# A change to a kernel

A Trainium2 kernel in raw Bass. Each change is traced through the code before it is run; then its result is given, and at the end why.

## The inputs

From the reference program:

~~~python
kernel_name = 'mk_macaron_d1_jaxref_r8_ae3ad2'
~~~

The reference program's inputs, by name, type and shape:

~~~text
L0_attn_x: float32 [4, 1024, 256]
L0_attn_Wq_sem: float32 [128, 256]
L0_attn_Wk_sem: float32 [128, 256]
L0_attn_Wq_geo: float32 [128, 256]
L0_attn_Wk_geo: float32 [128, 256]
L0_attn_Wv: float32 [256, 256]
L0_attn_Wo: float32 [256, 256]
L0_ffn_proj1: float32 [1024, 256]
L0_ffn_proj1_bias: float32 [1024]
L0_ffn_proj2: float32 [256, 1024]
L0_ffn_proj2_bias: float32 [256]
L0_ffn_gate_w: float32 [256, 8]
~~~

## The kernel

This version passes the check below. Parts that the changes do not touch are left out, as marked.

~~~python
from contextlib import ExitStack
import numpy as np
import concourse.bass as bass
from concourse import mybir
F32 = mybir.dt.float32
F32R = mybir.dt.float32r
BF16 = mybir.dt.bfloat16
ALU = mybir.AluOpType
ACT = mybir.ActivationFunctionType
AX = mybir.AxisListType
P = 128
B, S, D, HID, H = 4, 1024, 256, 1024, 16
DQ, DV = 16, 16
CH = 512
NCH = B * S // CH
CPB = S // CH
TT = CH // P
KT = D // P
MT = HID // P
GH = 4
HG = H // GH
NG = B * HG
QT = S // P
NPART = 3
Q_BLOCKS = (0, 0, 1, 1, 0, 2)
K_BLOCKS = (0, 1, 0, 1, 2, 0)
NB = len(Q_BLOCKS)
ROWS = NB * DQ
ROWS_M = ROWS + NPART
VW = 32
EPS = 1e-5
SCALE = 0.25
NEG = -3.0e38
RING = 3
PASSES = ((0, 0), (1, 0), (0, 1))
UNITS = [(c, j) for c in range(2) for j in range(4 * (c + 1))]
NU = len(UNITS)
def unit_span(c, j):
    q0 = max(CH * c, P * j)
    return q0, CH * (c + 1) - q0
DIAG = [u for u, (c, j) in enumerate(UNITS) if unit_span(c, j)[0] == P * j]
def score_items():
    items = []
    for i in range(QT):
        for part, k0 in enumerate(range(0, P * (i + 1), CH)):
            w = min(CH, P * (i + 1) - k0)
            per = min(GH, CH // w)
            items += [(i, part, tuple(range(h, h + per)), k0, w) for h in range(0, GH, per)]
    return items
ITEMS = score_items()
NI = len(ITEMS)
FIRST_HALF = sum(i < 4 for i, *_ in ITEMS)
STREAM = [("T1", 0)] + [("S", k) for k in range(FIRST_HALF + 4)] + [("T0", 0)] \
    + [("S", k) for k in range(FIRST_HALF + 4, NI)]
NS = len(STREAM)
def wait(eng, sem, value):
    if not isinstance(value, int) or value > 0:
        eng.wait_ge(sem, value)
def hold(eng, sem, value, passed):
    if not isinstance(value, int) or value > 0:
        eng.wait_ge(sem, value)
        eng.sem_inc(passed, 1)
def macaron(nc, x, w1t, w2t, wqkt, wvt, wot, b1, b2, cos, sin, out):
    ctx = ExitStack()
    with ctx:
# ... lines 66 to 73 stand in the diff
        w1 = sb(ctx, "w1", [P, 2, KT, HID], F32R)
        w2 = sb(ctx, "w2", [P, 2, MT, D], F32R)
        wo = sb(ctx, "wo", [P, 2, KT, D], F32R)
        b1_sb = sb(ctx, "b1_sb", [P, MT])
        hb2 = sb(ctx, "hb2", [P, D])
        ident = sb(ctx, "ident", [P, P])
        neg_half = sb(ctx, "neg_half", [P, TT])
        with ExitStack() as actx:
            wqk = sb(actx, "wqk", [P, 2, KT, 4 * P], F32R)
            wv = sb(actx, "wv", [P, 2, KT, D], F32R)
            cos_sb = sb(actx, "cos_sb", [P, S])
            sin_sb = sb(actx, "sin_sb", [P, S])
            weights = [(w1t, w1, KT, HID), (w2t, w2, MT, D), (wqkt, wqk, KT, 4 * P), (wvt, wv, KT, D),
                       (wot, wo, KT, D)]
            with ExitStack() as c:
                stage = [sb(c, f"stage{n}", [P, kt, w]) for n, (_, _, kt, w) in enumerate(weights)]
                w_loaded = [c.enter_context(nc.semaphore(f"w_loaded{n}")) for n in range(len(weights))]
                small_loaded = c.enter_context(nc.semaphore("small_loaded"))
                w_hi, w_lo = (c.enter_context(nc.semaphore(n)) for n in ("w_hi", "w_lo"))
                consts = c.enter_context(nc.semaphore("consts"))
                hb2_ready = c.enter_context(nc.semaphore("hb2_ready"))
                block = c.enter_context(nc.Block())
                @block.sync
                def _(sp):
                    for n, (src, _, kt, _) in enumerate(weights):
                        sp.dma_start(stage[n][:], src.rearrange("(k p) n -> p k n", p=P)).then_inc(w_loaded[n], 16)
                    sp.dma_start(b1_sb[:], b1).then_inc(small_loaded, 16)
                    sp.dma_start(hb2[:], b2.partition_broadcast(P)).then_inc(small_loaded, 16)
                    sp.dma_start(cos_sb[:], cos).then_inc(small_loaded, 16)
                    sp.dma_start(sin_sb[:], sin).then_inc(small_loaded, 16)
                    sp.wait_ge(small_loaded, 64)
                @block.scalar
                def _(act):
                    for n, (_, dst, _, _) in enumerate(weights):
                        act.wait_ge(w_loaded[n], 16)
                        nc.scalar.activation(dst[:, 0], stage[n][:], ACT.Copy).then_inc(w_hi, 1)
                    act.wait_ge(small_loaded, 64)
                    nc.scalar.activation(hb2[:], hb2[:], ACT.Copy, scale=0.5).then_inc(hb2_ready, 1)
                @block.vector
                def _(dve):
                    for n, (_, dst, _, _) in enumerate(weights):
                        dve.wait_ge(w_hi, n + 1)
                        nc.vector.tensor_tensor(dst[:, 1], stage[n][:], dst[:, 0].bitcast(F32),
                                                ALU.subtract).then_inc(w_lo, 1)
                @block.gpsimd
                def _(pool):
                    nc.gpsimd.memset(ident[:], 0.0).then_inc(consts, 1)
                    nc.gpsimd.memset(neg_half[:], -0.5).then_inc(consts, 1)
                    pool.wait_ge(consts, 2)
# ... lines 123 to 131 stand in the diff
    for n, (pw, pa) in enumerate(PASSES):
        last = nc.tensor.matmul(out, w(pw), acts(pa), start=(k == 0 and n == 0),
# ... lines 134 to 140 stand in the diff
    stats = sb(ctx, "stats", [P, 2, TT, 6])
    mv = sb(ctx, "mv", [P, 2, TT, 2])
    ve = sb(ctx, "ve", [P, 2, TT])
    rstd = sb(ctx, "rstd", [P, 2, TT])
    xn = [sb(ctx, f"xn{n}", [P, TT, D]) for n in range(2)]
    xt = [sb(ctx, f"xt{n}", [P, 2, KT, CH], F32R) for n in range(2)]
    NGB = 4
    g = sb(ctx, "g", [P, NGB, CH])
    h = sb(ctx, "h", [P, 2, MT, CH], F32R)
    rot = sb(ctx, "rot", [P, CH])
    res = sb(ctx, "res", [P, 2, CH])
    parts = sb(ctx, "parts", [P, 2, NPART, CH], BF16)
    hid_ps = ps(ctx, "hid_ps", [P, 2, CH])
    y_ps = ps(ctx, "y_ps", [P, 2, CH])
    tr_ps = ps(ctx, "tr_ps", [P, KT, CH])
    qkv_ps = ps(ctx, "qkv_ps", [P, 2, CH])
    x_loaded = sem("x_loaded")
    stats_done = [sem(f"stats_done{n}") for n in range(2)]
    mean_ready = [sem(f"mean_ready{n}") for n in range(2)]
    ve_ready = [sem(f"ve_ready{n}") for n in range(2)]
    rstd_ready = [sem(f"rstd_ready{n}") for n in range(2)]
    xn_ready = [sem(f"xn_ready{n}") for n in range(2)]
    xt_ps_ready = [sem(f"xt_ps_ready{n}") for n in range(2)]
    xt_hi = [sem(f"xt_hi{n}") for n in range(2)]
    xt_lo = [sem(f"xt_lo{n}") for n in range(2)]
    xb_ready, hid_done, gelu_done, h_hi, h_lo = (sem(n) for n in ("xb_ready", "hid_done", "gelu_done", "h_hi", "h_lo"))
    y_done, x1_ready = sem("y_done"), sem("x1_ready")
# ... lines 168 to 174 stand in the diff
    @block.sync
    def _(sp):
        def load(t):
            wait(sp, xn_ready[0], TT * t)
            wait(sp, xb_ready, TT * t)
# ... lines 180 to 195 stand in the diff
        load(1)
        with sp.Fori(1, NCH - 1) as t:
            load(t + 1)
            store(t - 1)
        store(NCH - 2)
        store(NCH - 1)
        for n in range(2):
            sp.wait_ge(stored[n], 2 * PER_STORE * (2 * NCH + 1))
    @block.gpsimd
    def _(pool):
        def rstd_of(n, t):
            hold(pool, mean_ready[n], TT * (t + 1), pool_passed)
            nc.gpsimd.tensor_scalar(ve[:, n], mv[:, n, :, 1], EPS, None, ALU.add).then_inc(ve_ready[n], 1)
            pool.wait_ge(ve_ready[n], t + 1)
            nc.gpsimd.tensor_tensor(rstd[:, n], ve[:, n], neg_half[:], ALU.pow).then_inc(rstd_ready[n], 1)
        def residual_base(t):
            pool.wait_ge(x_loaded, 16 * (t + 1))
            wait(pool, x1_ready, TT * t)
            for a in range(TT):
                nc.gpsimd.tensor_tensor(xb[:, a], x_in[:, a], hb2[:], ALU.add).then_inc(xb_ready, 1)
        rstd_of(0, 0)
        residual_base(0)
        rstd_of(0, 1)
        rstd_of(1, 0)
        residual_base(1)
        with pool.Fori(1, NCH - 1) as t:
            rstd_of(0, t + 1)
            rstd_of(1, t)
            residual_base(t + 1)
        rstd_of(1, NCH - 1)
    @block.scalar
    def _(act):
        def hidden(t, m):
            act.wait_ge(hid_done, MT * t + m + 1)
            wait(act, h_lo, MT * t + m + 1 - NGB)
            nc.scalar.activation(g[:, m % NGB], hid_ps[:, m % 2], ACT.Gelu, bias=b1_sb[:, m:m + 1]).then_inc(gelu_done, 1)
        def upper(t, m):
            act.wait_ge(gelu_done, MT * t + m + 1)
            nc.scalar.activation(h[:, 0, m], g[:, m % NGB], ACT.Copy).then_inc(h_hi, 1)
        def gelus(t, ms):
            for m in ms:
                hidden(t, m)
                if m > ms[0]:
                    upper(t, m - 1)
            upper(t, ms[-1])
        def xt_upper(n, t):
            for k in range(KT):
                act.wait_ge(xt_ps_ready[n], KT * t + k + 1)
                nc.scalar.activation(xt[n][:, 0, k], tr_ps[:, k], ACT.Copy).then_inc(xt_hi[n], 1)
        def qkv_parts(s):
            for i in range(4):
                act.wait_ge(stored[i % 2], 2 * PER_STORE * (2 * s + i // 2 + 1))
                if i % 2 == 0:
                    act.wait_ge(qkv_done, 6 * s + i + 1)
                    src = qkv_ps[:, i % 2]
                else:
                    act.wait_ge(rope_step, 8 * s + 4 * (i // 2) + 4)
                    src = rot[:]
                nc.scalar.activation(parts[:, i % 2, 0], src, ACT.Copy).then_inc(part0, 1)
                act.wait_ge(res_ready, 4 * s + i + 1)
                nc.scalar.activation(parts[:, i % 2, 1], res[:, i % 2], ACT.Copy).then_inc(part1, 1)
            for n in range(2):
                act.wait_ge(qkv_done, 6 * s + 5 + n)
                dst = v_all[:, bass.ds(s // CPB, 1), :, bass.ds(s % CPB, 1), 2 * n:2 * n + 2, :]
                nc.scalar.activation(dst.rearrange("p o g e a c -> p (o g) (e a) c"),
                                     qkv_ps[:, n].rearrange("p (a g c) -> p g a c", a=2, g=HG),
                                     ACT.Copy).then_inc(v_evac, 1)
        def body(t, first=False, last=False):
            gelus(t, range(0, MT // 2))
            if not first:
                xt_upper(1, t - 1)
            gelus(t, range(MT // 2, MT))
            if not last:
                xt_upper(0, t + 1)
            if not first:
                qkv_parts(t - 1)
        act.sem_inc(v_evac, 2)
        xt_upper(0, 0)
        body(0, first=True)
        with act.Fori(1, NCH - 1) as t:
# ... lines 276 to 280 left out
    def _(dve):
        def src_of(n, t, a):
            return x_in[:, a] if n == 0 else x1[:, bass.ds(TT * t + a, 1), :].rearrange("p o d -> p (o d)")
# ... lines 284 to 294 left out
        def ln_apply(n, t):
            dve.wait_ge(rstd_ready[n], t + 1)
            wait(dve, xt_ps_ready[n], KT * t)
# ... lines 298 to 310 left out
        def part_two(s, i):
            dve.wait_ge(part1, 4 * s + i + 1)
            nc.vector.tensor_tensor(parts[:, i % 2, 2], res[:, i % 2], parts[:, i % 2, 1],
                                    ALU.subtract).then_inc(part2, 1)
        def qkv_parts(s):
            for i in range(4):
                if i % 2:
                    dve.wait_ge(qkv_done, 6 * s + i + 1)
                    at = bass.ds((s % CPB) * CH, CH)
# ... lines 320 to 323 left out
                    nc.vector.tensor_tensor(res[0:64, 1], qkv_ps[64:128, 1], sin_sb[64:128, at], ALU.mult).then_inc(rope_step, 1)
                    nc.vector.tensor_tensor(res[64:128, 1], qkv_ps[0:64, 1], sin_sb[0:64, at], ALU.mult).then_inc(rope_step, 1)
# ... lines 326 to 328 left out
                src = rot[:] if i % 2 else qkv_ps[:, 0]
                nc.vector.tensor_tensor(res[:, i % 2], src, parts[:, i % 2, 0], ALU.subtract).then_inc(res_ready, 1)
# ... lines 331 to 334 left out
        def residual(t):
            dve.wait_ge(xb_ready, TT * (t + 1))
            for a in range(TT):
                dve.wait_ge(y_done, TT * t + 2 * (a // 2) + 2)
                nc.vector.scalar_tensor_tensor(
                    x1[:, bass.ds(TT * t + a, 1), :].rearrange("p o d -> p (o d)"),
                    y_ps[:, a // 2, (a % 2) * D:(a % 2 + 1) * D], 0.5, xb[:, a], ALU.mult,
                    ALU.add).then_inc(x1_ready, 1)
        def body(t, first=False, last=False):
            h_lower(t, range(0, MT // 2))
            if not last:
                ln_stats(0, t + 1)
            if not first:
                xt_lower(1, t - 1)
            if not last:
                ln_apply(0, t + 1)
            h_lower(t, range(MT // 2, MT))
            if not last:
                xt_lower(0, t + 1)
            if not first:
                qkv_parts(t - 1)
            residual(t)
            ln_stats(1, t)
            ln_apply(1, t)
        ln_stats(0, 0)
        ln_apply(0, 0)
        xt_lower(0, 0)
        body(0, first=True)
        with dve.Fori(1, NCH - 1) as t:
            body(t)
        body(NCH - 1, last=True)
        xt_lower(1, NCH - 1)
        qkv_parts(NCH - 1)
    @block.tensor
    def _(pe):
        def transposes(n, t):
            pe.wait_ge(xn_ready[n], TT * (t + 1))
            if n == 0:
                wait(pe, xt_lo[1], KT * (t - 1))
            else:
                wait(pe, xt_lo[0], KT * (t + 2) if not isinstance(t, int) else KT * min(t + 2, NCH))
            for k in range(KT):
                for a in range(TT):
                    last = nc.tensor.transpose(tr_ps[:, k, P * a:P * (a + 1)], xn[n][:, a, P * k:P * (k + 1)], ident[:])
                last.then_inc(xt_ps_ready[n], 1)
        def ffn_up(t, ms):
            pe.wait_ge(xt_lo[0], KT * (t + 1))
            for m in ms:
                wait(pe, gelu_done, MT * t + m - 1)
                for k in range(KT):
                    last = mm3(nc, hid_ps[:, m % 2], lambda p: w1[:, p, k, P * m:P * (m + 1)],
                               lambda p: xt[0][:, p, k], None, k, KT)
                last.then_inc(hid_done, 1)
        def ffn_down(t):
            pe.wait_ge(h_lo, MT * (t + 1))
            wait(pe, x1_ready, TT * t)
            for a in range(TT):
                for k in range(MT):
                    last = mm3(nc, y_ps[:, a // 2, (a % 2) * D:(a % 2 + 1) * D],
                               lambda p: h[:, p, k, P * a:P * (a + 1)], lambda p: w2[:, p, k], None, k, MT)
                last.then_inc(y_done, 1)
        def qkv(s):
            pe.wait_ge(xt_lo[1], KT * (s + 1))
            for m in range(4):
                if m < 2:
                    pe.wait_ge(v_evac, 2 * s + m + 1)
                else:
                    pe.wait_ge(res_ready, 4 * s + m - 1)
                for k in range(KT):
                    last = mm3(nc, qkv_ps[:, m % 2], lambda p: wqk[:, p, k, P * m:P * (m + 1)],
                               lambda p: xt[1][:, p, k], None, k, KT)
                last.then_inc(qkv_done, 1)
            for n in range(2):
                pe.wait_ge(res_ready, 4 * s + 3 + n)
                for a in range(2):
                    for k in range(KT):
                        tile = 2 * n + a
                        last = mm3(nc, qkv_ps[:, n, a * D:(a + 1) * D],
                                   lambda p: xt[1][:, p, k, P * tile:P * (tile + 1)],
                                   lambda p: wv[:, p, k], None, k, KT)
                last.then_inc(qkv_done, 1)
        def body(t, first=False, last=False):
            ffn_up(t, range(0, MT // 2))
            if not first:
                transposes(1, t - 1)
            ffn_up(t, range(MT // 2, MT))
            if not last:
                transposes(0, t + 1)
            if not first:
                qkv(t - 1)
            ffn_down(t)
        transposes(0, 0)
        body(0, first=True)
        with pe.Fori(1, NCH - 1) as t:
            body(t)
# ... lines 430 to 436 stand in the diff
    va = [sb(ctx, f"va{n}", [P, QT, GH, VW]) for n in range(RING)]
    probs = [sb(ctx, f"probs{n}", [P, GH, CH]) for n in range(RING)]
    ident_bf = sb(ctx, "ident_bf", [P, P], BF16)
    mask_bf = sb(ctx, "mask_bf", [P, P], BF16)
    mask_t_bf = sb(ctx, "mask_t_bf", [P, P], BF16)
    nmax = [sb(ctx, f"nmax{n}", [P, GH, 4]) for n in range(2)]
    pmax = sb(ctx, "pmax", [P, GH, 4, 2])
    n_row = [sb(ctx, f"n_row{n}", [GH * 4, P]) for n in range(2)]
    n_res = [sb(ctx, f"n_res{n}", [GH * 4, P]) for n in range(2)]
    n_part = [sb(ctx, f"n_part{n}", [GH * 4, NPART, P], BF16) for n in range(2)]
    o_sb = [sb(ctx, f"o_sb{n}", [P, CH]) for n in range(2)]
    st_ps = [ps(ctx, f"st_ps{n}", [P, 2, CH]) for n in range(2)]
    s_ps = ps(ctx, "s_ps", [P, 2, CH])
    pv_ps = ps(ctx, "pv_ps", [P, 2, CH])
    loaded = [sem(f"stack_loaded{n}") for n in range(RING)]
    consts, ones_rows, va_ready = sem("b_consts"), sem("ones_rows"), sem("va_ready")
    s_done, max_done, nmax1_ready = sem("s_done"), sem("max_done"), sem("nmax1_ready")
    nt_done, n_row_ready, split_step = sem("nt_done"), sem("n_row_ready"), sem("split_step")
    m_rows = [sem(f"m_rows{n}") for n in range(2)]
# ... lines 456 to 513 stand in the diff
        nc.gpsimd.memset(mask_bf[:], 0.0).then_inc(consts, 1)
        nc.gpsimd.memset(mask_t_bf[:], 0.0).then_inc(consts, 1)
        for r in range(RING):
            nc.gpsimd.memset(va[r][:, :, :, DV:VW], 1.0).then_inc(consts, 1)
        pool.wait_ge(consts, 3)
        nc.gpsimd.affine_select(out=mask_t_bf[:], in_=mask_t_bf[:], compare_op=ALU.is_ge, fill=NEG, base=0,
                                pattern=[[1, P]], channel_multiplier=-1).then_inc(consts, 1)
        nc.gpsimd.affine_select(out=ident_bf[:], in_=ident_bf[:], compare_op=ALU.not_equal, fill=1.0, base=0,
                                pattern=[[-1, P]], channel_multiplier=1).then_inc(consts, 1)
        nc.gpsimd.affine_select(out=mask_bf[:], in_=mask_bf[:], compare_op=ALU.is_ge, fill=NEG, base=0,
                                pattern=[[-1, P]], channel_multiplier=1).then_inc(consts, 1)
        def values(g, r):
            nc.gpsimd.tensor_copy(va[r][:, :, :, 0:DV],
                                  v_v[:, bass.ds(g, 1), :, :].rearrange("p o j (h d) -> p (o j) h d", h=GH)
                                  ).then_inc(va_ready, 1)
        def split(half, g):
            k = 2 * g + half
            hold(pool, n_row_ready, k + 1, pool_passed)
            nc.gpsimd.tensor_copy(n_part[half][:, 0], n_row[half][:]).then_inc(split_step, 1)
            pool.wait_ge(split_step, 4 * k + 1)
            nc.gpsimd.tensor_tensor(n_res[half][:], n_row[half][:], n_part[half][:, 0], ALU.subtract).then_inc(split_step, 1)
            hold(pool, split_step, 4 * k + 2, pool_passed)
# ... lines 536 to 544 stand in the diff
        split(0, 0)
        groups(pool, body)
    @block.vector
    def _(dve):
        for r in range(RING):
            nc.vector.memset(k_st[r][ROWS:ROWS_M], 1.0).then_inc(ones_rows, 1)
        def maxima(g, k):
            i, part, heads, _, w = ITEMS[k]
            dve.wait_ge(s_done, NI * g + k + 1)
            slot = (1 + STREAM[1:].index(("S", k))) % 2
            src = s_ps[:, slot, 0:w * len(heads)].rearrange("p (h k) -> p h k", k=w)
            h0, h1 = heads[0], heads[-1] + 1
            if i < 4:
                nc.vector.tensor_reduce(nmax[0][:, h0:h1, i], src, axis=AX.X, op=ALU.max, negate=True).then_inc(max_done, 1)
            else:
                nc.vector.tensor_reduce(pmax[:, h0:h1, i - 4, part], src, axis=AX.X, op=ALU.max).then_inc(max_done, 1)
        def all_maxima(g):
            for k in range(NI):
# ... lines 563 to 570 stand in the diff
    @block.scalar
    def _(act):
        def row(half, g):
            k = 2 * g + half
            x = STREAM.index((f"T{half}", 0))
            act.wait_ge(nt_done, k + 1)
            nc.scalar.activation(n_row[half][:], s_ps[0:GH * 4, x % 2, 0:P], ACT.Copy).then_inc(n_row_ready, 1)
        def exps(g, u):
            _, w = unit_span(*UNITS[u])
# ... lines 580 to 605 stand in the diff
    def _(pe):
        def slot_free(g, x):
            y = x - 2
            g, y = (g, y) if y >= 0 else (g - 1, y + NS)
            kind, k = STREAM[y]
            if isinstance(g, int) and (g < 0 or (g == 0 and y == 0)):
                return
            if kind == "S":
                pe.wait_ge(max_done, NI * g + k + 1)
            elif kind == "T0":
                pe.wait_ge(n_row_ready, 2 * g + 1)
            else:
                pe.wait_ge(n_row_ready, 2 * (g - 1) + 2)
        def stream(g, x, r):
            kind, k = STREAM[x]
            slot_free(g, x)
            if kind == "S":
                _, _, heads, k0, w = ITEMS[k]
                i = ITEMS[k][0]
                for n, hd in enumerate(heads):
                    o = s_ps[:, x % 2, n * w:(n + 1) * w]
                    diagonal = k0 + w == P * (i + 1)
                    last = nc.tensor.matmul(o, q_st[r][0:ROWS, i // 4, hd, P * (i % 4):P * (i % 4 + 1)],
                                            k_st[r][0:ROWS, hd, k0:k0 + w], start=True, stop=not diagonal)
                    if diagonal:
                        last = nc.tensor.matmul(o[:, w - P:w], ident_bf[:], mask_bf[:], start=False, stop=True)
                last.then_inc(s_done, 1)
                return
            if kind == "T0":
                pe.wait_ge(max_done, NI * g + FIRST_HALF)
            else:
# ... lines 637 to 663 stand in the diff
                last = nc.tensor.matmul(pv_ps[VW * hd:VW * (hd + 1), c, q0 - CH * c:q0 - CH * c + w],
# ... lines 665 to 686 stand in the diff
T_UNIT = {n: next(u for u in range(NU) if u * NS // NU <= STREAM.index((f"T{n}", 0)) < (u + 1) * NS // NU)
          for n in range(2)}
def phase_c(nc, ctx, sb, ps, x1, w1, w2, wo, b1_sb, hb2, ident, neg_half, o_d, out):
    sem = lambda name: ctx.enter_context(nc.semaphore(name))
    num = sb(ctx, "num", [P, KT, CH])
    den = sb(ctx, "den", [P, KT, CH])
    rden = sb(ctx, "rden", [P, KT, CH])
    att = sb(ctx, "att", [P, KT, CH])
    att_p = sb(ctx, "att_p", [P, 2, KT, CH], F32R)
    xb = sb(ctx, "c_xb", [P, TT, D])
    stats = sb(ctx, "c_stats", [P, TT, 6])
    mv = sb(ctx, "c_mv", [P, TT, 2])
    ve = sb(ctx, "c_ve", [P, TT])
    rstd = sb(ctx, "c_rstd", [P, TT])
    xn = sb(ctx, "c_xn", [P, TT, D])
    xt = sb(ctx, "c_xt", [P, 2, KT, CH], F32R)
    NGB = 4
    g = sb(ctx, "c_g", [P, NGB, CH])
    h = sb(ctx, "c_h", [P, 2, MT, CH], F32R)
    y = sb(ctx, "c_y", [P, TT, D])
    hid_ps = ps(ctx, "c_hid_ps", [P, 2, CH])
    y_ps = ps(ctx, "c_y_ps", [P, 2, CH])
    tr_ps = ps(ctx, "c_tr_ps", [P, KT, CH])
    wo_ps = ps(ctx, "c_wo_ps", [P, 2, CH])
    o_loaded, rden_ready, att_ready, att_hi, att_lo, wo_done, x2_ready = (
        sem(n) for n in ("o_loaded", "rden_ready", "att_ready", "att_hi", "att_lo", "wo_done", "x2_ready"))
    stats_done, mean_ready, ve_ready, rstd_ready, xn_ready = (
        sem(n) for n in ("c_stats_done", "c_mean_ready", "c_ve_ready", "c_rstd_ready", "c_xn_ready"))
    xt_ps_ready, xt_hi, xt_lo, xb_ready = (sem(n) for n in ("c_xt_ps_ready", "c_xt_hi", "c_xt_lo", "c_xb_ready"))
    hid_done, gelu_done, h_hi, h_lo = (sem(n) for n in ("c_hid_done", "c_gelu_done", "c_h_hi", "c_h_lo"))
    y_done, y_ready, y_stored = sem("c_y_done"), sem("c_y_ready"), sem("c_y_stored")
    dve_passed, pool_passed = sem("c_dve_passed"), sem("c_pool_passed")
    o_v = o_d.rearrange("(b k e s r) q -> b k s e r q", b=B, k=KT, s=2, r=DV)
    out_v = out.rearrange("(n a p) d -> n p a d", a=TT, p=P)
    block = ctx.enter_context(nc.Block())
    @block.sync
    def _(sp):
        def load(t):
            wait(sp, att_ready, t)
            for k in range(KT):
                for s, dst in ((0, num), (1, den)):
                    src = o_v[bass.ds(t // CPB, 1), k, s, :, :, bass.ds((t % CPB) * CH, CH)]
                    sp.dma_start(dst[:, k, :], src.rearrange("o e r q -> (o e) r q")).then_inc(o_loaded, 16)
        def store(t):
            sp.wait_ge(y_ready, TT * (t + 1))
            sp.dma_start(out_v[bass.ds(t, 1)].rearrange("o p a d -> (o p) a d"), y[:]).then_inc(y_stored, 16)
        load(0)
        load(1)
        load(2)
        store(0)
        with sp.Fori(1, NCH - 2) as t:
            load(t + 2)
            store(t)
        store(NCH - 2)
        store(NCH - 1)
        sp.wait_ge(y_stored, 16 * NCH)
    @block.gpsimd
    def _(pool):
        def norm(t):
            hold(pool, mean_ready, TT * (t + 1), pool_passed)
            nc.gpsimd.tensor_scalar(ve[:], mv[:, :, 1], EPS, None, ALU.add).then_inc(ve_ready, 1)
            pool.wait_ge(ve_ready, t + 1)
            nc.gpsimd.tensor_tensor(rstd[:], ve[:], neg_half[:], ALU.pow).then_inc(rstd_ready, 1)
        def residual_base(t):
            wait(pool, y_ready, TT * t)
            for a in range(TT):
                nc.gpsimd.tensor_tensor(xb[:, a], x1[:, bass.ds(TT * t + a, 1), :].rearrange("p o d -> p (o d)"),
                                        hb2[:], ALU.add).then_inc(xb_ready, 1)
        norm(0)
        residual_base(0)
        norm(1)
        residual_base(1)
        with pool.Fori(1, NCH - 1) as t:
            norm(t + 1)
            residual_base(t + 1)
    @block.scalar
    def _(act):
        def hidden(t, m):
            act.wait_ge(hid_done, MT * t + m + 1)
            wait(act, h_lo, MT * t + m + 1 - NGB)
# ... lines 767 to 780 left out
        def att_upper(t):
            act.wait_ge(att_ready, t + 1)
            wait(act, wo_done, TT * t)
            nc.scalar.activation(att_p[:, 0], att[:], ACT.Copy).then_inc(att_hi, 1)
        def body(t, nxt=True, second=True):
            gelus(t, range(MT // 2))
            gelus(t, range(MT // 2, MT))
            if nxt:
                xt_upper(t + 1)
            if second:
                att_upper(t + 2)
# ... lines 792 to 795 left out
        with act.Fori(1, NCH - 2) as t:
            body(t)
        body(NCH - 2, second=False)
        body(NCH - 1, nxt=False, second=False)
    @block.vector
    def _(dve):
        def x1_tile(t, a):
            return x1[:, bass.ds(TT * t + a, 1), :].rearrange("p o d -> p (o d)")
        def attention_rows(t):
            dve.wait_ge(o_loaded, 64 * (t + 1))
            wait(dve, att_lo, t)
# ... lines 807 to 817 left out
        def layernorm(t):
# ... lines 819 to 826 left out
            wait(dve, xt_ps_ready, KT * t)
# ... lines 828 to 840 left out
        def residual(t):
            dve.wait_ge(xb_ready, TT * (t + 1))
            wait(dve, y_stored, 16 * t)
# ... lines 844 to 847 left out
        def body(t, nxt=True, second=True):
            h_lower(t, range(MT // 2))
            if nxt:
                residual_attention(t + 1)
                layernorm(t + 1)
            h_lower(t, range(MT // 2, MT))
            if nxt:
                xt_lower(t + 1)
            if second:
                attention_rows(t + 2)
                att_lower(t + 2)
            residual(t)
# ... lines 860 to 867 left out
        with dve.Fori(1, NCH - 2) as t:
            body(t)
        body(NCH - 2, second=False)
        body(NCH - 1, nxt=False, second=False)
    @block.tensor
    def _(pe):
        def project(t):
            pe.wait_ge(att_lo, t + 1)
            wait(pe, x2_ready, TT * t)
# ... lines 877 to 881 left out
        def transposes(t):
            pe.wait_ge(xn_ready, TT * (t + 1))
            for k in range(KT):
                for a in range(TT):
                    last = nc.tensor.transpose(tr_ps[:, k, P * a:P * (a + 1)], xn[:, a, P * k:P * (k + 1)], ident[:])
                last.then_inc(xt_ps_ready, 1)
        def ffn_up(t, ms):
            pe.wait_ge(xt_lo, KT * (t + 1))
            for m in ms:
                wait(pe, gelu_done, MT * t + m - 1)
# ... lines 892 to 895 left out
        def ffn_down(t):
            pe.wait_ge(h_lo, MT * (t + 1))
            wait(pe, y_ready, TT * t)
# ... lines 899 to 903 left out
        def body(t, nxt=True):
            ffn_up(t, range(MT // 2))
            if nxt:
                project(t + 1)
            ffn_up(t, range(MT // 2, MT))
            if nxt:
                transposes(t + 1)
            ffn_down(t)
# ... lines 912 to 914 left out
        with pe.Fori(1, NCH - 1) as t:
            body(t)
        body(NCH - 1, nxt=False)
def rope_tables():
    inv_freq = (np.float32(1.0) / np.float32(10000.0) ** (np.arange(0, 8, 2, dtype=np.float32) / np.float32(8)))
    ang = np.arange(S, dtype=np.float32)[None, :] * inv_freq.astype(np.float32)[:, None]
    rows = np.arange(P) % 4
    sign = np.where(np.arange(P) < P // 2, 1.0, -1.0).astype(np.float32)
    return np.cos(ang)[rows], np.sin(ang)[rows] * sign[:, None]
def kernel(**inputs):
# ... lines 925 to 927 left out
    def rows(w):
        return w.reshape(H, 2, 4, D).transpose(1, 0, 2, 3).reshape(P, D)
    wqk = np.concatenate([rows(a[n]) for n in ("attn_Wq_sem", "attn_Wq_geo", "attn_Wk_sem", "attn_Wk_geo")])
    cos, sin = rope_tables()
    arrays = {
        "x": a["attn_x"].reshape(B * S, D),
# ... lines 934 to 939 left out
    args = [nc.dram_tensor(k, v.shape, mybir.dt.from_np(v.dtype), kind="ExternalInput").ap() for k, v in arrays.items()]
    args.append(nc.dram_tensor("out_0", (B * S, D), F32, kind="ExternalOutput").ap())
    macaron(nc, *args)
    r = run_bass_kernel_spmd(nc, [arrays], core_ids=[0])
    return r.results[0]["out_0"].reshape(B, S, D)
~~~

## The check

Each version is built for the chip and then run in the instruction-level simulator with its race detector on. The run must end, and the outputs must be finite and agree with the reference within bounds. A version can fail by a data race, a semaphore race, a deadlock, NaN or inf, wrong values, a read of memory that it has not written, or a refusal by the build. The simulator fills memory that was never written with NaN and refuses most reads of bytes that still belong to an earlier tile. The race detector takes semaphore waits and drains, with what follows from them, as order. Queue order serves between TensorE's matmuls and transposes, except in the row-tile case below; on another engine it does not order a compute instruction's write after an earlier compute instruction's read, whatever the distance. It also counts as data races, when nothing orders them, two engines on one PSUM bank and 32-partition quadrant, reads included; two matmuls from different row tiles of one tiling mode into one bank and quadrant; and two Pool instructions in which different Q7 cores both read or both write the same 16 partitions, the cores being counted from each operand's start partition. A wait on an engine's compute instruction covers its earlier compute instructions. Most reads of SBUF or PSUM bytes last written under another tensor's name are refused, padding included.

## Change 1, to the kernel above

~~~diff
--- before.py
+++ after.py
@@ -66,8 +66,8 @@
         sem = lambda name: ctx.enter_context(nc.semaphore(name))
         sb = lambda c, name, shape, dt=F32: c.enter_context(nc.sbuf_tensor(name, shape, dt))
         ps = lambda c, name, shape, dt=F32: c.enter_context(nc.psum_tensor(name, shape, dt))
-        q_stack_d = nc.dram_tensor("q_stack_d", (B, H, ROWS, S), BF16).ap()
-        k_stack_d = nc.dram_tensor("k_stack_d", (B, H, ROWS, S), BF16).ap()
+        q_parts_d = nc.dram_tensor("q_parts_d", (B, NPART, H * DQ, S), BF16).ap()
+        k_parts_d = nc.dram_tensor("k_parts_d", (B, NPART, H * DQ, S), BF16).ap()
         o_d = nc.dram_tensor("o_d", (NG * GH * VW, S), F32).ap()
         x1 = sb(ctx, "x1", [P, NCH * TT, D])
         v_all = sb(ctx, "v_all", [P, B, HG, CPB, TT, GH * DV])
@@ -123,9 +123,9 @@
                     nc.gpsimd.affine_select(out=ident[:], in_=ident[:], compare_op=ALU.not_equal, fill=1.0,
                                             base=0, pattern=[[-1, P]], channel_multiplier=1).then_inc(consts, 1)
             phase_a(nc, actx, sb, ps, x, x1, v_all, w1, w2, wqk, wv, b1_sb, hb2, ident, neg_half, cos_sb,
-                    sin_sb, q_stack_d, k_stack_d)
+                    sin_sb, q_parts_d, k_parts_d)
         with ExitStack() as bctx:
-            phase_b(nc, bctx, sb, ps, v_all, ident, q_stack_d, k_stack_d, o_d)
+            phase_b(nc, bctx, sb, ps, v_all, ident, q_parts_d, k_parts_d, o_d)
         with ExitStack() as cctx:
             phase_c(nc, cctx, sb, ps, x1, w1, w2, wo, b1_sb, hb2, ident, neg_half, o_d, out)
 def mm3(nc, out, w, acts, w_last, k, nk):
@@ -134,7 +134,7 @@
                                 stop=(k == nk - 1 and n == len(PASSES) - 1))
     return last
 def phase_a(nc, ctx, sb, ps, x, x1, v_all, w1, w2, wqk, wv, b1_sb, hb2, ident, neg_half, cos_sb, sin_sb,
-            q_stack_d, k_stack_d):
+            q_parts_d, k_parts_d):
     sem = lambda name: ctx.enter_context(nc.semaphore(name))
     x_in = sb(ctx, "x_in", [P, TT, D])
     xb = sb(ctx, "xb", [P, TT, D])
@@ -168,7 +168,7 @@
     qkv_done, v_evac, rope_step = sem("qkv_done"), sem("v_evac"), sem("rope_step")
     part0, res_ready, part1, part2 = (sem(n) for n in ("part0", "res_ready", "part1", "part2"))
     stored = [sem(f"stored{n}") for n in range(2)]
-    PER_STORE = 16 * NB
+    PER_STORE = 16
     dve_passed, pool_passed = sem("a_dve_passed"), sem("a_pool_passed")
     block = ctx.enter_context(nc.Block())
     x_v = x.rearrange("(n a p) d -> n p a d", a=TT, p=P)
@@ -180,16 +180,12 @@
             sp.dma_start(x_in[:], x_v[bass.ds(t, 1)].rearrange("o p a d -> (o p) a d")).then_inc(x_loaded, 16)
         def store(s):
             for i in range(4):
-                dst, blocks = ((q_stack_d, Q_BLOCKS), (k_stack_d, K_BLOCKS))[i // 2]
-                half = i % 2
+                dst = (q_parts_d, k_parts_d)[i // 2].rearrange("b n (c j) q -> b j c n q", j=4)
                 sp.wait_ge(part2, 4 * s + i + 1)
-                for blk, part in enumerate(blocks):
-                    for jj in range(2):
-                        row = blk * DQ + (2 * half + jj) * 4
-                        d = dst[bass.ds(s // CPB, 1), :, row:row + 4, bass.ds((s % CPB) * CH, CH)]
-                        i_ = sp.dma_start(d.rearrange("o h d q -> (o h) d q"),
-                                          parts[64 * jj:64 * jj + 64, i % 2, part, :])
-                        i_.then_inc(stored[i % 2], 16)
+                for jj in range(2):
+                    d = dst[bass.ds(s // CPB, 1), 2 * (i % 2) + jj, :, :, bass.ds((s % CPB) * CH, CH)]
+                    sp.dma_start(d.rearrange("o c n q -> (o c) n q"),
+                                 parts[64 * jj:64 * jj + 64, i % 2]).then_inc(stored[i % 2], 16)
         sp.sem_inc(stored[0], 2 * PER_STORE)
         sp.sem_inc(stored[1], 2 * PER_STORE)
         load(0)
@@ -430,7 +426,7 @@
         body(NCH - 1, last=True)
         transposes(1, NCH - 1)
         qkv(NCH - 1)
-def phase_b(nc, ctx, sb, ps, v_all, ident, q_stack_d, k_stack_d, o_d):
+def phase_b(nc, ctx, sb, ps, v_all, ident, q_parts_d, k_parts_d, o_d):
     sem = lambda name: ctx.enter_context(nc.semaphore(name))
     q_st = [sb(ctx, f"q_st{n}", [P, 2, GH, CH], BF16) for n in range(RING)]
     k_st = [sb(ctx, f"k_st{n}", [P, GH, S], BF16) for n in range(RING)]
@@ -456,58 +452,56 @@
     st_done, exp_done, pv_done = (sem(n) for n in ("st_done", "exp_done", "pv_done"))
     o_ready, pool_passed = sem("o_ready"), sem("b_pool_passed")
     o_stored = [sem(f"o_stored{n}") for n in range(2)]
-    EXP0, PV0, O0, OS0 = 2, RING, 2, 16
     NCONST = 6 + RING
-    qs_v = q_stack_d.rearrange("b (e h) r q -> (b e) r h q", h=GH)
-    ks_v = k_stack_d.rearrange("b (e h) r q -> (b e) r h q", h=GH)
+    PER_LOAD = 16 * 3 * NB
+    qs_v = q_parts_d.rearrange("b n (e h r) q -> b n e r h q", h=GH, r=DQ)
+    ks_v = k_parts_d.rearrange("b n (e h r) q -> b n e r h q", h=GH, r=DQ)
     o_v = o_d.rearrange("(g p) q -> g p q", p=P)
     v_v = v_all[:].rearrange("p b g c a w -> p (b g) (c a) w")
     block = ctx.enter_context(nc.Block())
     def groups(eng, body):
-        with eng.Fori(0, (NG - 1) // RING) as i:
-            for r in range(RING):
-                body(RING * i + r, i, r)
-        body(NG - 1, (NG - 1) // RING, (NG - 1) % RING, last=True)
+        body(0, 0)
+        with eng.Fori(0, (NG - 1) // RING - 1) as i:
+            for r in range(1, RING + 1):
+                body(RING * i + r, r % RING)
+        for g in range(NG - RING, NG):
+            body(g, g % RING)
+    def is_last(g):
+        return isinstance(g, int) and g == NG - 1
     @block.sync
     def _(sp):
         def load(g, r):
-            for half in range(2):
-                src = qs_v[bass.ds(g, 1), :, :, CH * half:CH * (half + 1)]
-                sp.dma_start(q_st[r][0:ROWS, half], src.rearrange("o r h q -> (o r) h q")).then_inc(loaded[r], 16)
-            sp.dma_start(k_st[r][0:ROWS], ks_v[bass.ds(g, 1)].rearrange("o r h q -> (o r) h q")).then_inc(loaded[r], 16)
+            for n in range(NB):
+                rows = slice(DQ * n, DQ * (n + 1))
+                src = ks_v[bass.ds(g // HG, 1), K_BLOCKS[n], bass.ds(g % HG, 1)]
+                sp.dma_start(k_st[r][rows], src.rearrange("o e r h q -> (o e r) h q")).then_inc(loaded[r], 16)
+                for half in range(2):
+                    src = qs_v[bass.ds(g // HG, 1), Q_BLOCKS[n], bass.ds(g % HG, 1), :, :, CH * half:CH * (half + 1)]
+                    sp.dma_start(q_st[r][rows, half], src.rearrange("o e r h q -> (o e r) h q")).then_inc(loaded[r], 16)
         def max_rows(half, g, r):
             sp.wait_ge(split_step, 4 * (2 * g + half) + 4)
             for part in range(NPART):
                 sp.dma_start(q_st[r][ROWS + part:ROWS + part + 1, half].rearrange("p h q -> p (h q)"),
                              n_part[half][:, part, :]).then_inc(m_rows[half], 16)
         def store(c, g):
-            sp.wait_ge(o_ready, O0 + 2 * g + c + 1)
+            sp.wait_ge(o_ready, 2 * g + c + 1)
             sp.dma_start(o_v[bass.ds(g, 1), :, CH * c:CH * (c + 1)].rearrange("o p q -> (o p) q"),
                          o_sb[c][:]).then_inc(o_stored[c], 16)
-        def body(g, i, r, last=False, load_next=True):
-            if not last and load_next:
+        def body(g, r):
+            max_rows(1, g, r)
+            if not isinstance(g, int) or g + 2 < NG:
                 sp.wait_ge(st_done, 2 * NU * g + 1)
                 load(g + 2, (r + 2) % RING)
-            max_rows(1, g, r)
-            if not last:
+            if not isinstance(g, int) or g + 1 < NG:
                 max_rows(0, g + 1, (r + 1) % RING)
             store(0, g)
             store(1, g)
-        for c in range(2):
-            sp.sem_inc(o_stored[c], OS0)
         load(0, 0)
         load(1, 1)
         max_rows(0, 0, 0)
-        n = (NG - 1) // RING
-        with sp.Fori(0, n - 1) as i:
-            for r in range(RING):
-                body(RING * i + r, i, r)
-        for r in range(RING):
-            g = RING * (n - 1) + r
-            body(g, n - 1, r, load_next=g + 2 < NG)
-        body(NG - 1, n, (NG - 1) % RING, last=True)
+        groups(sp, body)
         for c in range(2):
-            sp.wait_ge(o_stored[c], OS0 + 16 * NG)
+            sp.wait_ge(o_stored[c], 16 * NG)
     @block.gpsimd
     def _(pool):
         nc.gpsimd.memset(ident_bf[:], 0.0).then_inc(consts, 1)
@@ -536,9 +530,9 @@
             nc.gpsimd.tensor_copy(n_part[half][:, 1], n_res[half][:]).then_inc(split_step, 1)
             pool.wait_ge(split_step, 4 * k + 3)
             nc.gpsimd.tensor_tensor(n_part[half][:, 2], n_res[half][:], n_part[half][:, 1], ALU.subtract).then_inc(split_step, 1)
-        def body(g, i, r, last=False):
+        def body(g, r):
             split(1, g)
-            if not last:
+            if not is_last(g):
                 values(g + 1, (r + 1) % RING)
                 split(0, g + 1)
         values(0, 0)
@@ -563,8 +557,8 @@
                 maxima(g, k)
             dve.wait_ge(max_done, NI * (g + 1))
             nc.vector.tensor_reduce(nmax[1][:], pmax[:], axis=AX.X, op=ALU.max, negate=True).then_inc(nmax1_ready, 1)
-        def body(g, i, r, last=False):
-            if not last:
+        def body(g, r):
+            if not is_last(g):
                 all_maxima(g + 1)
         all_maxima(0)
         groups(dve, body)
@@ -580,26 +574,27 @@
             for hp in range(2):
                 act.wait_ge(st_done, 2 * (NU * g + u) + hp + 1)
                 if hp == 0:
-                    act.wait_ge(pv_done, PV0 + NU * g + u - RING + 1)
+                    wait(act, pv_done, NU * g + u - RING + 1)
                 nc.scalar.activation(probs[u % RING][:, 2 * hp:2 * hp + 2, 0:w], st_ps[hp][:, :, 0:w], ACT.Exp,
                                      scale=SCALE).then_inc(exp_done, 1)
         def evacuate(c, g):
             last_unit = 3 if c == 0 else NU - 1
-            act.wait_ge(pv_done, PV0 + NU * g + last_unit + 1)
-            act.wait_ge(o_stored[c], OS0 + 16 * g)
+            act.wait_ge(pv_done, NU * g + last_unit + 1)
+            wait(act, o_stored[c], 16 * g)
             nc.scalar.activation(o_sb[c][:], pv_ps[:, c], ACT.Copy).then_inc(o_ready, 1)
-        def body(g, i, r, last=False):
+        def body(g, r):
             for u in range(NU):
                 exps(g, u)
                 if u == T_UNIT[1]:
                     row(1, g)
-                if u == T_UNIT[0] and not last:
+                if u == T_UNIT[0] and not is_last(g):
                     row(0, g + 1)
                 if u == 5:
                     evacuate(0, g)
-            evacuate(1, g)
-        act.sem_inc(exp_done, EXP0)
-        act.sem_inc(o_ready, O0)
+                if u == 1 and not (isinstance(g, int) and g == 0):
+                    evacuate(1, g - 1)
+            if is_last(g):
+                evacuate(1, g)
         row(0, 0)
         groups(act, body)
     @block.tensor
@@ -637,27 +632,26 @@
                 pe.wait_ge(nmax1_ready, g)
             nc.tensor.matmul(s_ps[0:GH * 4, x % 2, 0:P], nmax[int(kind[1])][:].rearrange("p h t -> p (h t)"),
                              ident[:], start=True, stop=True).then_inc(nt_done, 1)
-        def scores(g, u, r):
+        def scores(g, u, hp, r):
             c, j = UNITS[u]
             q0, w = unit_span(c, j)
-            if (c, j) in ((0, 0), (1, 0)):
+            if j == 0 and hp == 0:
                 pe.wait_ge(m_rows[c], 16 * NPART * (g + 1))
-            for hp in range(2):
-                pe.wait_ge(exp_done, EXP0 + 2 * (NU * g + u) + hp - 1)
-                for n in range(2):
-                    hd = 2 * hp + n
-                    last = nc.tensor.matmul(st_ps[hp][:, n, 0:w], k_st[r][0:ROWS_M, hd, P * j:P * (j + 1)],
-                                            q_st[r][0:ROWS_M, c, hd, q0 - CH * c:q0 - CH * c + w],
-                                            start=True, stop=u not in DIAG)
-                    if u in DIAG:
-                        last = nc.tensor.matmul(st_ps[hp][:, n, 0:P], ident_bf[:], mask_t_bf[:], start=False, stop=True)
-                last.then_inc(st_done, 1)
+            wait(pe, exp_done, 2 * (NU * g + u) + hp - 1)
+            for n in range(2):
+                hd = 2 * hp + n
+                last = nc.tensor.matmul(st_ps[hp][:, n, 0:w], k_st[r][0:ROWS_M, hd, P * j:P * (j + 1)],
+                                        q_st[r][0:ROWS_M, c, hd, q0 - CH * c:q0 - CH * c + w],
+                                        start=True, stop=u not in DIAG)
+                if u in DIAG:
+                    last = nc.tensor.matmul(st_ps[hp][:, n, 0:P], ident_bf[:], mask_t_bf[:], start=False, stop=True)
+            last.then_inc(st_done, 1)
         def sums(g, u, r):
             c, j = UNITS[u]
             q0, w = unit_span(c, j)
-            pe.wait_ge(exp_done, EXP0 + 2 * (NU * g + u) + 2)
+            pe.wait_ge(exp_done, 2 * (NU * g + u) + 2)
             if j == 0:
-                pe.wait_ge(o_ready, O0 + 2 * g + c - 1)
+                wait(pe, o_ready, 2 * g + c - 1)
                 if c == 0:
                     pe.wait_ge(va_ready, g + 1)
             for hd in range(GH):
@@ -665,22 +659,30 @@
                                         va[r][:, j, hd, :], probs[u % RING][:, hd, 0:w],
                                         start=j == 0, stop=j == 4 * (c + 1) - 1)
             last.then_inc(pv_done, 1)
-        def body(g, i, r, last=False):
+        def body(g, r):
             nxt = (r + 1) % RING
+            def stream_step(u, n):
+                run = range(u * NS // NU, (u + 1) * NS // NU)
+                for x in run[n:n + 1] if n < 2 else run[2:]:
+                    if x == 1 and not is_last(g):
+                        pe.wait_ge(loaded[nxt], PER_LOAD * ((g + 1) // RING + 1))
+                    if not is_last(g) or x == 0:
+                        stream(g + 1, x, nxt)
             for u in range(NU):
-                scores(g, u, r)
-                for x in range(u * NS // NU, (u + 1) * NS // NU):
-                    if x == 1 and not last:
-                        pe.wait_ge(loaded[nxt], 48 * (i + (r + 1) // RING + 1))
-                    if not last or x == 0:
-                        stream(g + 1, x, nxt)
+                scores(g, u, 0, r)
+                stream_step(u, 0)
+                scores(g, u, 1, r)
+                stream_step(u, 1)
                 if u:
                     sums(g, u - 1, r)
-            sums(g, NU - 1, r)
-        pe.sem_inc(pv_done, PV0)
+                elif not (isinstance(g, int) and g == 0):
+                    sums(g - 1, NU - 1, (r - 1) % RING)
+                stream_step(u, 2)
+            if is_last(g):
+                sums(g, NU - 1, r)
         pe.wait_ge(consts, NCONST)
         pe.wait_ge(ones_rows, RING)
-        pe.wait_ge(loaded[0], 48)
+        pe.wait_ge(loaded[0], PER_LOAD)
         for x in range(1, NS):
             stream(0, x, 0)
         groups(pe, body)
~~~

### Trace

1. Hunks, in order.
 - DRAM scratch becomes `q_parts_d`/`k_parts_d`, shape (4, 3, 256, 1024), and is renamed through the calls.
 - `PER_STORE` goes from 96 to 16. The phase A `store` issues 2 DMAs per i.
 - Phase B drops the offsets EXP0, PV0, O0 and OS0, adds `PER_LOAD`, and replaces the `groups` walk.
 - SP: 18 loads per group; `max_rows(1, g)` moves ahead of the load.
 - Pool and DVE: new body signatures.
 - ACT: `evacuate(1, g-1)` moves to u == 1 of the next group.
 - PE: `scores` is split by hp, stream steps are interleaved, and `sums(g-1, NU-1)` moves into the next body.

2. Phase A layout. Weight rows put partition 64·jj + 4·h + d on the projections. The view `"b n (c j) q -> b j c n q"` stores c = 4h+d with j = 2·(i%2)+jj at row 4c+j = 16h + 4d + j. The old order inside a head was 4j+d. Does the permutation break the score? Q and K take the same one (`i // 2` only picks the tensor), and the contraction runs over all 16 rows, so it does not. Source `parts[64*jj:64*jj+64, i % 2]` is [64, 3, 512] and the destination is (1·64, 3, 512), so the shapes match. All 4 j, 64 c, 3 n, 2 column halves and 4 batches are written.

3. Phase A counts. Each store i adds 2·16 = 32 to `stored[i%2]`, starting from 32. ACT waits for 32·(2s + i//2 + 1), which is the start value plus all earlier stores of that slot. The final wait is 32·17 = 32 + 16·32. `part2` is raised by DVE after `part1`, so all three parts exist when the DMA is issued. The next store on a slot can start only after ACT has waited for the full previous count, so no partial DMA counts mix.

4. Load shapes. `"b n (e h r) q"` with h=4, r=16 gives head 4e+h; `g // HG` and `g % HG` give batch and e. The K source is (1·1·16, 4, 1024) into `k_st[r][rows]`, [16, 4, 1024]. The Q source is (16, 4, 512) into `q_st[r][rows, half]`. Six blocks fill rows 0–95; rows 96–98 still come from `ones_rows` and `max_rows`. Increments are 6·3·16 = 288 = `PER_LOAD`.

5. Loop walk. NG = 16. `body(0, 0)`, then i = 0..3 with r = 1..3 gives g = 1..12, then 13, 14, 15. The ring is r % 3 = g % 3. SP loads g+2 for g ≤ 13, so groups 0..15 are each loaded once. PE's `PER_LOAD * ((g + 1) // RING + 1)`: g=0 waits 288 on slot 1; g=2 waits 576 on slot 0; g=14 waits 1728 on slot 0, its sixth load. These match.

6. Ring reuse. `load(g + 2)` overwrites the slot of g-1 after `sp.wait_ge(st_done, 2 * NU * g + 1)`, the first score matmul of g. PE issues every score of g-1 earlier, and its S items earlier still. A wait on an engine's compute instruction covers its earlier compute instructions, so the reads are finished.

7. Stream numbers. NI = 1+2+4+4+5+6+8+8 = 38, FIRST_HALF = 11, NS = 40, NU = 12, T0 at index 16. Runs are 0–2, 3–5, 6–9, 10–12, 13–15, 16–19 and so on. Hence T_UNIT[1] = 0 and T_UNIT[0] = 5. `run[0:1]`, `run[1:2]`, `run[2:]` cover each run once, in order.

8. Can PE wait on ACT for something behind itself? x=2 waits for `row(1, g)`, which follows `exps(g, 0)`; both scores of u=0 precede x=2, and T1 is x=0. x=18 waits for `row(0, g+1)`, after `exps(g, 5)`; x=18 lies in step 2, after both scores of u=5. `exps(g, 5)` needs 12g+3 sums, that is through (g, 2), already issued. No cycle.

9. Probs and st_ps without offsets. `exps` u waits for 12g+u-2 sums, so unit u-3 has been consumed; g=0, u≤2 skips. The delayed `sums(g-1, 11)` runs in body g at u=0, before `exps(g, 2)` needs 12g. `scores` waits for 2(12g+u)+hp-1, exactly the exp of (u-1, hp), which frees `st_ps[hp]`. The delayed sum uses `(r - 1) % RING` for `va` and 11 % 3 = 2 for `probs`, both right.

10. Does Pool overwrite `va` too soon? `values(g+1)` reuses the slot of g-2. Pool has by then waited on `n_row_ready` 2g+2, thus on T1 in PE body g. `sums(g-2, 11)` ran in body g-1, earlier on PE. The extra delay of one body stays inside the three slots.

11. `pv_ps`: bank c=0 or c=1. `evacuate(1, g-1)` reads bank 1 after pv_done 12g; `sums(g, 0..3)` write bank 0. `sums(g, 4)` waits for o_ready 2g, which is that evacuation. `sums(g, 0)` waits for 2g-1, `evacuate(0, g-1)`. The ACT order is evacuate(1, g-1) at u=1 and then (0, g) at u=5, so the o_ready counts stay in order. The Trainium skill's PSUM page makes same bank and quadrant access by two engines a collision; here no such pair is unordered.

12. SP order against the delayed evacuation. SP in body g-1 ends with `store(1, g-1)`, which needs ACT at u=1 of group g. Reaching that needs `max_rows(0, g)` and `load(g+1)`, both issued earlier in SP's body g-1. It does not need `max_rows(1, g)`, required only at u=4. So SP gets on to `max_rows(1, g)` in time. Start: `max_rows(0, 0)` feeds scores(0, 0), `exps(0, 0)` and `row(1, 0)` lead to `max_rows(1, 0)`, then `load(2)`. End: `sums(15, 11)` and `evacuate(1, 15)` are called under `is_last`, and 16·16 stores meet the final wait.

13. Shared counters and small buffers. `n_part[1]` and `n_row[1]` are rewritten only after T1(g), which follows scores(g-1, 4) and its wait on `m_rows[1]`. The half 0 case follows scores(g, 0) likewise. The skill's DMA page warns about two transfers sharing one semaphore; each `loaded`, `m_rows` and `o_stored` batch has been waited in full before the next batch on it starts.

14. Register-valued waits. `evacuate(1, g-1)` at g=1 waits for `o_stored[1]` ≥ 0, true at once and correct, since `o_sb[1]` has no earlier store. The other loop values stay positive. `(g + 1) // RING` is a division by 3 in a loop expression; the shown code already divides such values by 2. Nothing printed refuses either.

15. Forecast. Buffers, banks and counts balance from the first group to the last. The riskiest new access is the late `sums(g-1, NU-1)` on bank 1 beside the late `evacuate(1, g-1)`; `wait(pe, o_ready, 2 * g + c - 1)` with the 12g wait on `pv_done` closes it. What doubt remains is the zero-valued wait and the division by 3. A pass is expected.

Verdict before the run: it passes the check (chance of passing: 85 in 100).

### Result

The version passed the check.

## Why change 1 passed

A near version deadlocked:

~~~text
DeadlockException: Deadlock detected!
simulate(): machine quiescent with 52 timeline(s) still parked — deadlock:
  core 0 I-1894: parked on SemWait { wait: SyncWait { sync_type: semaphore, id: 162, ant_name: Some("o_ready"), wait_mode: sem_ge_imm, wait_value: Some(2), wait_reg: None }, receive_overhead_ns: 0 }
  core 0 I-2300: parked on SemWait { wait: SyncWait { sync_type: semaphore, id: 155, ant_name: Some("n_row_ready"), wait_mode: sem_ge_reg, wait_value: None, wait_reg: Some("Pool_tmp_2297") }, receive_overhead_ns: 8 }
[cut]
~~~

From that version to this one:

~~~diff
--- before.py
+++ after.py
@@ -663,5 +663,6 @@
             nxt = (r + 1) % RING
             def stream_step(u, n):
-                for x in range(u * NS // NU, (u + 1) * NS // NU)[n:n + 1]:
+                run = range(u * NS // NU, (u + 1) * NS // NU)
+                for x in run[n:n + 1] if n < 2 else run[2:]:
                     if x == 1 and not is_last(g):
                         pe.wait_ge(loaded[nxt], PER_LOAD * ((g + 1) // RING + 1))
~~~

The easiest place to break was `stream_step`, which cuts each unit's run of stream items into three. NS = 40 over NU = 12 gives runs of 3, except 6–9, 16–19, 26–29 and 36–39, which hold 4. The tail `run[2:]` issues the fourth item.

The near version's `[n:n + 1]` dropped x = 9, 19, 29 and 39. In body 0, x = 9 is S item 8 of group 1. With 38 from group 0, `s_done` reaches only 52 by x = 15. x = 16 is T0 and raises none. `slot_free` for x = 17 needs `max_done` 53, and `maxima` needs `s_done` 53 first, which x = 17 itself would raise. PE likely stops there; its line is cut from the message.

The printed waits agree. `o_ready` ≥ 2 fits `store(1, 0)`, whose `evacuate(1, 0)` comes at u == 1 of the next body. The register wait on `n_row_ready` fits Pool's `split(1, 1)`, fed by T1 at x = 0 of that body.

The rule comes from the code: these counters are absolute, so every stream item must be issued once. With it, the delayed `sums` and `evacuate` also close: `sums(g, 4)` waits `o_ready` 2g.

The trace in hindsight. The forecast was right. Step 7 decided it: `run[0:1]`, `run[1:2]` and `run[2:]` cover each run once, including the four runs of 4. It did not say what a lost fourth item would do. Steps 8 to 12 correctly close the cross-engine order and the late bank 1 evacuation. Recounted: NI 38, T0 at 16, T_UNIT 0 and 5, load count 288, last wait 1728. The pass settles step 14's doubts, the zero-valued register wait and the division by 3, for this build and simulator; a chip run is not run.

To carry over. When a change interleaves a run of counted items in slices, compute every run's length and check that the slices cover the longest one, since a dropped item leaves absolute semaphore counts short and can stall the stream.
